# A change to a kernel

A Trainium2 kernel in raw Bass. Each change is traced through the code before it is run; then its result is given, and at the end why.

## The inputs

From the reference program:

~~~python
kernel_name = 'mk_macaron_d4_jaxref_r8_1ab274'
~~~

The reference program's inputs, by name, type and shape:

~~~text
L0_attn_x: float32 [1, 2048, 128]
L0_attn_w_qkv: float32 [128, 384]
L0_attn_w_out: float32 [128, 128]
L0_attn_pos_bias: float32 [44, 16]
L0_attn_scale_embed: float32 [44, 8]
L0_attn_if_gain: float32 [16]
L0_ffn_w_gate: float32 [352, 128]
L0_ffn_w_up: float32 [352, 128]
L0_ffn_w_down: float32 [128, 352]
L1_attn_wq: float32 [128, 128]
L1_attn_bq: float32 [128]
L1_attn_wk: float32 [128, 128]
L1_attn_bk: float32 [128]
L1_attn_wv: float32 [128, 128]
L1_attn_bv: float32 [128]
L1_attn_wo: float32 [128, 128]
L1_attn_bo: float32 [128]
L1_ffn_wqkv: float32 [2, 128, 1536]
L1_ffn_q_scale: float32 [2, 64]
L1_ffn_k_scale: float32 [2, 64]
L1_ffn_wo: float32 [2, 512, 128]
L1_ffn_ln_g: float32 [2, 128]
L1_ffn_ln_b: float32 [2, 128]
L1_ffn_w1: float32 [2, 128, 682]
L1_ffn_b1: float32 [2, 682]
L1_ffn_w2: float32 [2, 341, 128]
L1_ffn_b2: float32 [2, 128]
L2_attn_Wq: float32 [128, 128]
L2_attn_bq: float32 [128]
L2_attn_Wk: float32 [128, 128]
L2_attn_bk: float32 [128]
L2_attn_Wv: float32 [128, 128]
L2_attn_bv: float32 [128]
L2_attn_Wo: float32 [128, 128]
L2_attn_bo: float32 [128]
L2_ffn_w_router: float32 [8, 128]
L2_ffn_w1: float32 [128, 2048]
L2_ffn_w2: float32 [2048, 128]
L3_attn_Wq: float32 [128, 128]
L3_attn_bq: float32 [128]
L3_attn_Wk: float32 [128, 128]
L3_attn_bk: float32 [128]
L3_attn_Wv: float32 [128, 128]
L3_attn_bv: float32 [128]
L3_attn_Wp: float32 [128, 128]
L3_attn_bp: float32 [128]
L3_attn_rel_bias_table: float32 [32, 16]
L3_ffn_Wr: float32 [128, 8]
L3_ffn_br: float32 [8]
L3_ffn_W1: float32 [8, 128, 512]
L3_ffn_b1: float32 [8, 512]
L3_ffn_W2: float32 [8, 512, 128]
L3_ffn_b2: float32 [8, 128]
~~~

## The kernel

This version passes the check below. Parts that the changes do not touch are left out, as marked.

~~~python
from contextlib import ExitStack
import numpy as np
import concourse.bass as bass
from concourse import mybir
ALU = mybir.AluOpType
ACT = mybir.ActivationFunctionType
AXX = mybir.AxisListType.X
F32 = mybir.dt.float32
BF16 = mybir.dt.bfloat16
I32 = mybir.dt.int32
N = 2048
NT = 16
OFFS = list(range(41)) + [128, 48, 192]
NJ = len(OFFS)
PAD = 192
NEG = -1.0e30
MAGIC = 1.5 * 2.0 ** 22
SPLIT = 2.0 ** 22 + 1.0
NSTAGE = 12
START = 0
def const_arrays():
    f = np.float32
    c = {}
    ident = np.eye(128, dtype=f)
    shift = np.zeros((128, 128), f)
    shift[np.arange(127), np.arange(1, 128)] = 1
    carry = np.zeros((128, 128), f)
    carry[127, 0] = 1
    blk = (np.arange(128)[:, None] // 8 == np.arange(16)[None, :]).astype(f)
    blk8 = (np.arange(128)[:, None] // 8 == np.arange(128)[None, :] // 8).astype(f)
    c["c_mats"] = np.concatenate([ident, ident[::-1], shift, carry, blk, blk8], axis=1)
    sel = np.zeros((2, 3, 16, 2, 128), f)
    for k in range(2):
        for h in range(16):
            sel[k, :, h, k, 8 * h:8 * h + 8] = 1
    c["c_sel"] = sel.reshape(96, 256)
    t = np.arange(128)[:, None, None] + 128 * np.arange(2)[None, :, None]
    c["c_lmask"] = np.where(t < np.array(OFFS)[None, None, :], f(NEG), f(0)).astype(f).reshape(128, 2 * NJ)
    p = np.arange(128)[:, None]
    k = np.arange(192)[None, :] - 64
    d = p - k
    band = np.where((d >= 0) & (d <= 64), f(0), f(NEG)).astype(f)
    first = np.where(k < 0, f(NEG), band).astype(f)
    c["c_band"] = np.concatenate([band, first], axis=1)
    half = np.arange(0, 64, 2, dtype=f)
    inv = (f(1) / np.power(f(10000), half / f(64))).astype(f)
    fr = np.arange(N, dtype=f)[:, None] * inv[None, :]
    base = (half + f(0.4 * 64)) / f(1.4 * 64)
    power = (np.arange(N, dtype=f) - f(N // 2)) / f(32)
    sc = np.power(base[None, :], power[:, None]).astype(f)
    co, si = np.cos(fr), np.sin(fr)
    rt = np.stack([np.concatenate([co * sc, co * sc], 1), np.concatenate([-si * sc, si * sc], 1),
                   np.concatenate([co / sc, co / sc], 1), np.concatenate([-si / sc, si / sc], 1)], 1)
    c["c_rot"] = np.ascontiguousarray(rt.astype(f).reshape(NT, 128, 256).transpose(1, 0, 2)).reshape(128, NT * 256)
    idx = (f(np.pi / 2) * np.arange(1, N + 1, dtype=f) / f(N)).astype(f)
    scs = np.stack([np.sin(idx), np.cos(idx)], 1).astype(f)
    c["c_sc"] = np.ascontiguousarray(scs.reshape(NT, 128, 2).transpose(1, 0, 2)).reshape(128, 32)
    lt = (np.arange(8)[None, :] < np.arange(8)[:, None]).astype(f).reshape(1, 64)
    eye = np.eye(8, dtype=f).reshape(1, 64)
    c["c_lt"] = np.repeat(np.concatenate([lt, eye], 1), 128, 0)
    ang = np.arange(N, dtype=f)[None, :] * (f(1) / np.power(f(10000), np.arange(0, 8, 2, dtype=f) / f(8))).astype(f)[:, None]
    co, si = np.cos(ang).astype(f), np.sin(ang).astype(f)
    c["c_rot8"] = np.tile(np.stack([np.concatenate([co, co]), np.concatenate([-si, si])], 1), (16, 1, 1)).astype(f)
    n = np.arange(0, 256)
    big = 16 + (np.log(np.maximum(n, 1).astype(f) / f(16)) / f(np.log(8.0)) * f(16)).astype(np.int32)
    bucket = np.where(n < 16, n, np.minimum(big, 31))
    hot = np.zeros((32, 2, 384), f)
    neg = np.zeros((16, 2, 384), f)
    for y in range(383):
        for v, dl in ((0, 255 - y), (1, y - 127)):
            if dl >= 0:
                hot[bucket[dl], v, y] += 1
                hot[31, v, y] -= 1
            else:
                neg[:, v, y] = NEG
    c["c_hot"] = hot.reshape(32, 768)
    c["c_neg"] = neg.reshape(16, 768)
    return c
class Queue:
    def __init__(self, sem):
        self.sem, self.count, self.items, self.waited = sem, 0, [], {}
    def wait(self, *tokens):
        for t in tokens:
            if not t:
                continue
            if isinstance(t, list):
                self.wait(*t)
            elif self.waited.get(t[0].num, 0) < t[1]:
                self.waited[t[0].num] = t[1]
                self.items.append(lambda e, t=t: e.wait_ge(t[0], t[1]))
    def do(self, fn, *tokens):
        self.wait(*tokens)
        self.count += 1
        self.items.append(lambda e: fn(e).then_inc(self.sem, 1))
        return (self.sem, self.count)
    def now(self):
        return (self.sem, self.count) if self.count else None
    def tt(self, o, a, b, op, *w):
        return self.do(lambda e: e.tensor_tensor(o, a, b, op), *w)
    def ts(self, o, a, s1, s2, op0, op1, *w):
        if op1 is None:
            return self.do(lambda e: e.tensor_scalar(o, a, s1, None, op0), *w)
        return self.do(lambda e: e.tensor_scalar(o, a, s1, s2, op0, op1), *w)
    def stt(self, o, a, s, b, op0, op1, *w):
        return self.do(lambda e: e.scalar_tensor_tensor(o, a, s, b, op0, op1), *w)
    def red(self, o, a, op, *w, neg=None, mag=None):
        return self.do(lambda e: e.tensor_reduce(o, a, AXX, op, negate=neg, apply_absolute_value=mag), *w)
    def copy(self, o, a, *w):
        return self.do(lambda e: e.tensor_copy(o, a), *w)
    def act(self, o, a, f, *w, bias=0.0, scale=1.0, acc=None):
        return self.do(lambda e: e.activation(o, a, f, bias=bias, scale=scale, accum_out=acc), *w)
    def fill(self, o, v, *w):
        return self.do(lambda e: e.memset(o, v), *w)
    def recip(self, o, a, *w):
        return self.do(lambda e: e.reciprocal(o, a), *w)
    def mm(self, parts, *w):
        def fn(e):
            for o, l, r, a, z in parts:
                last = e.matmul(o, l, r, start=a, stop=z, skip_group_check=True)
            return last
        return self.do(fn, *w)
    def tr(self, parts, ident, *w):
        def fn(e):
            for o, a in parts:
                k = a.shape[0]
                last = e.transpose(o, a, ident[0:k, 0:k])
            return last
        return self.do(fn, *w)
class DmaSem:
    def __init__(self, sem):
        self.sem, self.count = sem, 0
    def load(self, q, o, a, *w):
        q.wait(*w)
        self.count += 16
        q.items.append(lambda e: e.dma_start(o, a).then_inc(self.sem, 16))
        return (self.sem, self.count)
class Arena:
    def __init__(self, t, size):
        self.t, self.size, self.at = t, size, 0
    def f32(self, *shape, parts=128):
        n = int(np.prod(shape))
        a = self.t[0:parts, self.at:self.at + n]
        self.at += n + (n & 1)
        assert self.at <= self.size, ("arena", self.at, self.size)
        return shaped(a, shape)
    def bf16(self, *shape, parts=128):
        n = int(np.prod(shape))
        m = (n + 1) // 2
        a = self.t[0:parts, self.at:self.at + m].bitcast(BF16)
        self.at += m + (m & 1)
        assert self.at <= self.size, ("arena", self.at, self.size)
        return shaped(a[:, 0:n], shape)
def shaped(a, shape):
    if len(shape) == 1:
        return a
    names = "abcd"[:len(shape)]
    return a.rearrange("p (%s) -> p %s" % (" ".join(names), " ".join(names)),
                       **{x: s for x, s in zip(names[1:], shape[1:])})
def bc(a, shape, *at):
    for x in at:
        a = a.unsqueeze(x)
    return a.broadcast_to(list(shape))
class Prog:
    pass
def build(nc, I, out, scr, stop=NSTAGE):
    ctx = ExitStack()
    with ctx:
        def sb(name, n):
            return ctx.enter_context(nc.sbuf_tensor(name, [128, n], F32))
        def sem(name):
            return ctx.enter_context(nc.semaphore(name))
        g = Prog()
        g.I, g.scr = I, scr
        g.X = shaped(sb("X", 2048)[:, :], (NT, 128))
        g.XN = shaped(sb("XN", 2048)[:, :], (NT, 128))
        g.XT = sb("XT", 2052)
        g.C = sb("C", 128 * 4 + 16 + 128)
        g.identb = ctx.enter_context(nc.sbuf_tensor("identb", [128, 128], BF16))
        g.st = shaped(sb("st", 96)[:, :], (NT, 6))
        g.mv = shaped(sb("mv", 32)[:, :], (NT, 2))
        g.rs = sb("rs", 16)
        g.half = sb("halves", 16)
        g.wr = Arena(sb("WR", 4200), 4200)
        g.ar = Arena(sb("AR", 41500), 41500)
        ps = ctx.enter_context(nc.psum_tensor("ps", [128, 4096], F32))
        g.ps = ps
        g.bank = [ps[:, 512 * b:512 * b + 512] for b in range(8)]
        g.free = [None] * 8
        V, A, G, P, S = (Queue(sem(n)) for n in ("s_dve", "s_act", "s_pool", "s_pe", "s_sp"))
        g.V, g.A, g.G, g.P, g.S = V, A, G, P, S
        g.l0_ready = False
        g.d_x, g.d_c, g.d_w, g.d_out, g.d_scr, g.d_w2 = (
            DmaSem(sem(n)) for n in ("d_x", "d_c", "d_w", "d_out", "d_scr", "d_w2"))
        g.d_st = [DmaSem(sem("d_st%d" % i)) for i in range(2)]
        g.d_ms = [DmaSem(sem("d_ms%d" % i)) for i in range(4)]
        g.d_ps = [DmaSem(sem("d_ps%d" % i)) for i in range(2)]
        g.d_h, g.d_r, g.d_b = (DmaSem(sem(n)) for n in ("d_h", "d_r", "d_b"))
        g.t_x = g.d_x.load(S, g.X, I["L0_attn_x"])
        g.t_c = g.d_c.load(S, g.C[:, :], I["c_mats"])
        g.ident, g.anti, g.shift, g.carry = (g.C[:, 128 * i:128 * i + 128] for i in range(4))
        g.blk = g.C[:, 512:528]
        g.blk8 = g.C[:, 528:656]
        g.t_half = V.fill(g.half[:, :], -0.5)
        V.copy(g.identb[:, :], g.ident, g.t_c)
        barrier(g)
        stages = [l0_ffn, l0_attn, l0_ffn, l1_ffn, l1_attn, l1_ffn,
                  l2_ffn, l2_attn, l2_ffn, l3_ffn, l3_attn, l3_ffn]
        for n in range(START, stop):
            g.ar.at = 0
            g.stage = n
            stages[n](g)
            barrier(g)
        t = g.d_out.load(S, out, g.X, g.V.now(), g.A.now(), g.G.now())
        S.wait(t, *[(d.sem, d.count) for d in [g.d_scr] + g.d_ps])
        block = ctx.enter_context(nc.Block())
        @block.vector
        def _(e):
            for f in V.items:
                f(e)
        @block.scalar
        def _(e):
            for f in A.items:
                f(e)
        @block.gpsimd
        def _(e):
            for f in G.items:
                f(e)
        @block.tensor
        def _(e):
            for f in P.items:
                f(e)
        @block.sync
        def _(e):
            for f in S.items:
                f(e)
        assert max(q.count for q in (V, A, G, P, S)) < 60000
def barrier(g):
    tokens = [q.now() for q in (g.V, g.A, g.G, g.P)]
    for q in (g.V, g.A, g.G, g.P, g.S):
        q.wait(*tokens)
    g.free = [None] * 8
def normalize(g, src, dst, *w):
    V, G = g.V, g.G
    ts = [V.do(lambda e, i=i: e.bn_stats(g.st[:, i, :], src[:, i, :]), *w) for i in range(NT)]
    for i in range(NT):
        t = V.do(lambda e, i=i: e.bn_aggr(g.mv[:, i, :], g.st[:, i, :]), ts[i])
    t = V.ts(g.rs[:, :], g.mv[:, :, 1], 1e-5, None, ALU.add, None, t)
    t = G.tt(g.rs[:, :], g.rs[:, :], g.half[:, :], ALU.pow, t, g.t_half)
    return [V.ts(dst[:, i, :], src[:, i, :], g.mv[:, i, 0:1], g.rs[:, i:i + 1], ALU.subtract, ALU.mult, t)
            for i in range(NT)]
def turn(g, src, dst, ready, scale=None, bias=None, shifted=False, banks=(0, 1)):
    A, V, P = g.A, g.V, g.P
    out = []
    for c in range(4):
        b = banks[c % len(banks)]
        t = P.tr([(g.bank[b][:, 128 * k:128 * k + 128], src[:, 4 * c + k, :]) for k in range(4)],
                 g.ident, g.free[b], ready[4 * c:4 * c + 4])
        cols = slice(512 * c, 512 * c + 512)
        if shifted:
            a = A.act(dst[0:64, cols], g.bank[b][0:64, :], ACT.Copy, t)
            v = V.copy(dst[64:128, 512 * c + 1:512 * c + 513], g.bank[b][64:128, :], t)
            g.free[b] = [a, v]
            out.append([a, v])
        elif scale is not None:
            g.free[b] = A.act(dst[:, cols], g.bank[b], ACT.Identity, t, scale=scale, bias=bias)
            out.append(g.free[b])
        else:
            g.free[b] = A.act(dst[:, cols], g.bank[b], ACT.Copy, t)
            out.append(g.free[b])
    return out
def quant(g, dst, src, ng, m, *w):
    V, G = g.V, g.G
    a, b, c, s, r = m
    sh = [128, ng, 16]
    ai = c.bitcast(I32)
    t = V.red(s, src, ALU.max, *w, mag=True)
    t1 = V.ts(r, s, (1.0 / 6.0) * (1.0 + 2.0 ** -22), 1e-12, ALU.mult, ALU.max, t)
    ts = V.ts(s, s, 1.0 / 6.0, 1e-12, ALU.mult, ALU.max, t)
    t = V.recip(r, r, t1)
    t = V.tt(a, src, bc(r, sh, 2), ALU.mult, t)
    t2 = V.stt(b, a, SPLIT, a, ALU.mult, ALU.subtract, t)
    t3 = g.A.act(c, a, ACT.Abs, t)
    t3 = V.ts(ai, c, 1.0, None, ALU.is_lt, None, t3)
    t2 = V.stt(b, a, SPLIT, b, ALU.mult, ALU.subtract, t2)
    t4 = V.ts(a, a, MAGIC, -MAGIC, ALU.add, ALU.add, t2, t3)
    t = V.do(lambda e: e.copy_predicated(b, ai, a), t4)
    return V.tt(dst, b, bc(s, sh, 2), ALU.mult, t, ts)
def l0_ffn(g):
    V, A, G, P, S = g.V, g.A, g.G, g.P, g.S
    ar = g.ar
    if not g.l0_ready:
        g.l0_ready = True
        g.wr.at = 0
        g.wgu = g.wr.f32(704)
        g.wdt = g.wr.f32(3, 128)
        W = ar.f32(1120)
        wq = W[:, 0:768].rearrange("p (a b) -> p a b", a=6)
        tz = V.fill(W[:, 0:768], 0.0)
        for k, name in ((0, "L0_ffn_w_gate"), (1, "L0_ffn_w_up")):
            for m in range(3):
# ... lines 301 to 315 left out
        ar.at = 0
    H = ar.f32(2, 4, 352)
    SG = ar.f32(2, 352)
    HT = ar.f32(2, 3, 512)
# ... lines 320 to 327 left out
    tT = turn(g, g.XN, g.XT, tx)
# ... lines 329 to 354 left out
        parts = []
# ... lines 356 to 369 left out
def l0_attn(g):
    V, A, G, P, S = g.V, g.A, g.G, g.P, g.S
    ar = g.ar
    I = g.I
    W = ar.f32(512)
# ... lines 375 to 381 left out
    QT = ar.f32(2048)
    KT = ar.f32(PAD + 2048)
    VT = ar.f32(PAD + 2048)
    NPR, LS, LT = 12, 4, 8
    PR = ar.f32(7, 512)
    PV = ar.f32(8, 512)
    PR = [PR[:, i, :] for i in range(7)] + [g.XN[:, 4 * i:4 * i + 4, :].rearrange("p a b -> p (a b)") for i in range(4)]
    PV = [PV[:, i, :] for i in range(8)] + [g.XT[:, 512 * i:512 * i + 512] for i in range(4)]
    S8 = ar.f32(6, 512)
    SM = ar.f32(4, NJ, 16)
    mx = ar.f32(4, 16)
    sm = ar.f32(4, 16)
    EP = ar.bf16(4, NJ, 3, 16)
    ET = ar.bf16(2, NJ // 2, 512, parts=96)
    YT = ar.f32(512)
# ... lines 397 to 402 left out
    tw = g.d_w.load(S, sel32, I["c_sel"])
# ... lines 404 to 413 left out
    tT = turn(g, g.XN, g.XT, tn)
    tq = []
    for c in range(4):
        for k, dst, o in ((0, QT, 0), (1, KT, PAD), (2, VT, PAD)):
# ... lines 418 to 423 left out
    g.free[2] = g.free[3] = [g.free[2], g.free[3]]
# ... lines 425 to 430 left out
        def product(j):
            s = f["npr"] % 11
            f["npr"] += 1
            q = G if s % 4 == 3 else V
            o = PAD + 512 * c - OFFS[j]
            made[j] = s, q.tt(PR[s], QT[:, 512 * c:512 * c + 512], KT[:, o:o + 512], ALU.mult,
                              tq[:c + 1], tk, prf[s])
        def gather(j, first, last):
            gr, b = j // 8, j // 8 % 2
            s, t = made[j]
            p = 32 * ((j % 8) // 2)
            prf[s] = P.mm([(g.bank[b][p:p + 32, :], W2[:, j, :], PR[s], j % 2 == 0, j % 2 == 1)],
                          t, g.free[b] if first else None, tW)
            if last:
                n = 128 if gr < 5 else 64
                g.free[b] = A.act(S8[0:n, gr, :], g.bank[b][0:n, :], ACT.Copy, prf[s], s8f[gr])
                ts8[c, gr] = g.free[b]
        js = []
        for gr in range(6):
# ... lines 450 to 461 left out
        def lift(k):
            v = g.ps[:, 1024:1024 + 704]
            parts = [(v[:, 128 * gr:min(704, 128 * gr + 128)],
                      S8[0:128 if gr < 5 else 64, gr, 128 * k:128 * k + 128]) for gr in range(6)]
            t = P.tr(parts, g.ident, [ts8[c, gr] for gr in range(6)], g.free[2])
            for gr in range(6):
                s8f[gr] = t
            t = V.tt(SM[:, k, :, :].rearrange(flat), v, posb.rearrange(flat), ALU.add, t, f["sm"], tw)
            g.free[2] = t
            if c == 0 and k < 2:
                t = V.tt(SM[:, k, :, :], SM[:, k, :, :], bc(lmask[:, k, :], [128, NJ, 16], 2), ALU.add, t)
            tkn[k] = V.red(mx[:, k, :], SM[:, k, :, :].rearrange("p j h -> p h j"), ALU.max, t)
        def expo(k):
            t = V.tt(SM[:, k, :, :], SM[:, k, :, :], bc(mx[:, k, :], [128, NJ, 16], 1), ALU.subtract, tkn[k])
            tkn[k] = A.act(SM[:, k, :, :], SM[:, k, :, :], ACT.Exp, t)
        def norm(k):
            t = V.red(sm[:, k, :], SM[:, k, :, :].rearrange("p j h -> p h j"), ALU.add, tkn[k])
            t = V.recip(sm[:, k, :], sm[:, k, :], t)
            t = V.tt(sm[:, k, :], sm[:, k, :], gain, ALU.mult, t)
            t = V.tt(SM[:, k, :, :], SM[:, k, :, :], bc(sm[:, k, :], [128, NJ, 16], 1), ALU.mult, t)
            tkn[k] = A.act(EP[:, k, :, 0, :], SM[:, k, :, :], ACT.Copy, t, f["ep"])
        def split(k):
            t = G.tt(SM[:, k, :, :], SM[:, k, :, :], EP[:, k, :, 0, :], ALU.subtract, tkn[k])
            t1 = A.act(EP[:, k, :, 1, :], SM[:, k, :, :], ACT.Copy, t)
            tkn[k] = G.tt(EP[:, k, :, 2, :], SM[:, k, :, :], EP[:, k, :, 1, :], ALU.subtract, t, t1)
        def drop(n):
            v = g.bank[4].bitcast(BF16)[0:96, 0:512]
            t = P.tr([(v[:, 128 * k:128 * k + 128], EP[:, k, 2 * n:2 * n + 2, :, :].rearrange("p a b c -> p (a b c)"))
                      for k in range(4)], g.identb, [tkn[k] for k in range(4)], g.free[4])
            g.free[4] = tet[c, n] = A.act(ET[:, c % 2, n, :], v, ACT.Copy, t, etf[c % 2])
            if n == 21:
                f["sm"] = [tkn[k] for k in range(4)]
                f["ep"] = t
# ... lines 495 to 521 left out
        def through(j):
            s = j % NPR
            pvf[s - 1] = P.mm([(g.bank[7], W[:, 384:512], PV[s - 1], j == 1, j == NJ - 1)], pair[j],
                              g.free[7] if j == 1 else None)
        def close():
            t = A.act(YT, g.bank[7], ACT.Copy, pvf[(NJ - 1) % NPR - 1], f["yt"])
            g.free[7] = t
            f["yt"] = P.tr([(g.bank[4][:, 128 * k:128 * k + 128], YT[:, 128 * k:128 * k + 128]) for k in range(4)],
                           g.ident, t, g.free[4])
            xs = g.X[:, 4 * c:4 * c + 4, :].rearrange("p a b -> p (a b)")
            g.free[4] = V.tt(xs, g.bank[4], xs, ALU.add, f["yt"])
# ... lines 533 to 543 left out
def weave(*lists):
    order = sorted((a + (b - a) * (i + 0.5) / len(x), k, i) for k, (x, a, b) in enumerate(lists) for i in range(len(x)))
    for _, k, i in order:
        lists[k][0][i]()
def l1_ffn(g):
    V, A, G, P, S = g.V, g.A, g.G, g.P, g.S
    ar = g.ar
    I = g.I
# ... lines 552 to 556 left out
    tb = g.d_b.load(S, b32, I["c_band"])
    tband = V.copy(band, b32, tb)
    mark = ar.at
    XF = g.XN
    tx = tn
    for l in range(2):
        ar.at = mark
        g.wr.at = 0
        WQ = g.wr.f32(1536)
        WO = g.wr.f32(4, 128)
# ... lines 567 to 569 left out
        LG = g.wr.f32(2)
        B2 = g.wr.f32(128)
        QS = g.wr.f32(4, 64)
# ... lines 573 to 580 left out
        tw = g.d_w2.load(S, QS, I["h_qs"][l])
        KTA = ar.f32(4, 64 + 2048)
        rq = ar.f32(NT, 256)
        QK = ar.f32(3, 1024)
        T2 = ar.f32(1024)
        SQ = ar.f32(1024)
        QT = ar.f32(3, 4, 128)
        VS = ar.f32(7, 512)
        VP = ar.f32(8, 512, parts=64)
        rn = ar.f32(4, 16)
        nb = ar.f32(2, 8)
        rs = ar.f32(3, 8)
        PB = ar.f32(3, 8, 192)
        PT = ar.f32(2, 8, 128)
        PTP = ar.f32(2, 8, 128, parts=64)
        OT = ar.f32(2, 4, 128)
# ... lines 597 to 599 left out
        tT = turn(g, XF, g.XT, tx, shifted=True)
        nbk = [0]
        def bank():
            b = 4 + nbk[0] % 4
            nbk[0] += 1
            return b
# ... lines 606 to 609 left out
        def proj(i, j):
            b = bank()
            t = P.mm([(g.bank[b], g.XT[:, 128 * i:128 * i + 128], WQ[:, 512 * j:512 * j + 512], True, True)],
                     g.free[b], tT[i // 4], tT[max(0, i * 128 - 1) // 512], tz, tw)
            if j < 2:
                sq = A.act(SQ[:, 512 * j:512 * j + 512], g.bank[b], ACT.Square, t, last["sq"])
                tpr[i, j] = b, t, sq
            else:
                tv1 = A.act(VS[:, i % 7, :], g.bank[b], ACT.Copy, t, vfree[i % 7])
                tv2 = V.copy(VP[:, i % 8, :], g.bank[b][64:128, :], tv1, vpfree[i % 8], tz)
                g.free[b] = tv[i] = [tv1, tv2]
        def proj_q(i):
            proj(i, 0)
        def proj_k(i):
            proj(i, 1)
        def proj_v(i):
            proj(i, 2)
# ... lines 627 to 651 left out
        def turn_q(i):
            b = bank()
            t = P.tr([(g.bank[b][:, 128 * k:128 * k + 128], QK[:, i % 3, 128 * k:128 * k + 128]) for k in range(4)],
                     g.ident, g.free[b], qkr[i])
            qkfree[i % 3] = t
            g.free[b] = tqt[i] = A.act(QT[:, i % 3, :, :].rearrange("p a b -> p (a b)"), g.bank[b], ACT.Copy, t,
                                       qtfree[i % 3])
        def turn_k(i):
            b = bank()
            t = P.tr([(g.bank[b][:, 128 * k:128 * k + 128], QK[:, i % 3, 512 + 128 * k:640 + 128 * k]) for k in range(4)],
                     g.ident, g.free[b], qkr[i])
            qkfree[i % 3] = t
            g.free[b] = tkt[i] = A.act(KTA[:, :, 64 + 128 * i:192 + 128 * i],
                                       g.bank[b].rearrange("p (a b) -> p a b", a=4), ACT.Copy, t)
        def place():
            return {h: g.bank[2 * (h % 2) + h // 4][:, 192 * (h // 2 % 2):192 * (h // 2 % 2) + 192] for h in range(8)}
# ... lines 668 to 684 left out
        def exps(i, heads):
            where = place()
            for h in heads:
                te[i] = A.act(PB[:, i % 3, h, :], where[h], ACT.Exp,
                              tnb[i], pbfree[i % 3], scale=rn[:, i % 4, h:h + 1], bias=nb[:, i % 2, h:h + 1],
                              acc=rs[:, i % 3, h:h + 1])
            last["s"] = nbfree[i % 2] = rnfree[i % 4] = te[i]
        def exps0(i):
            exps(i, (0, 1, 2))
        def exps1(i):
            exps(i, (3, 4, 5))
        def exps2(i):
            exps(i, (6, 7))
        def divide(i):
            t = V.recip(rs[:, i % 3, :], rs[:, i % 3, :], te[i])
            tp[i] = V.tt(PB[:, i % 3, :, :], PB[:, i % 3, :, :], bc(rs[:, i % 3, :], [128, 8, 192], 2), ALU.mult, t)
# ... lines 701 to 714 left out
        def turn_weights0(i):
            turn_weights(i, 0)
        def turn_weights1(i):
            turn_weights(i, 1)
# ... lines 719 to 733 left out
        def outward(i):
            b = bank()
            t = P.mm([(g.bank[b][:, 0:128], OT[:, i % 2, k, :], WO[:, k, :], k == 0, k == 3) for k in range(4)],
                     tot[i], g.free[b])
            otfree[i % 2] = t
            g.free[b] = V.tt(XF[:, i, :], g.bank[b][:, 0:128], XF[:, i, :], ALU.add, t, tT)
            return g.free[b]
# ... lines 741 to 748 left out
        ar.at = mark
        H2 = ar.f32(NT, 128)
        GS = ar.f32(2, 512)
        HT = ar.f32(3, 2048)
# ... lines 753 to 767 left out
        tT = turn(g, H2, g.XT, ti, scale=LG[:, 0:1], bias=LG[:, 1:2])
# ... lines 769 to 771 left out
        for c in range(4):
            th[c] = []
            for m in range(3):
                r = min(128, 341 - 128 * m)
                b = 2 + 2 * (n % 2)
                rh = g.XT[:, 512 * c:512 * c + 512]
                t1 = P.mm([(g.bank[b + 1][0:r, :], W1[:, 341 + 128 * m:341 + 128 * m + r], rh, True, True)], tT[c], g.free[b + 1])
                t0 = P.mm([(g.bank[b][0:r, :], W1[:, 128 * m:128 * m + r], rh, True, True)], g.free[b])
                t1 = A.act(GS[0:r, n % 2, :], g.bank[b + 1][0:r, :], ACT.Gelu, t1, gf[n % 2], bias=B1[0:r, 3 + m:4 + m])
# ... lines 781 to 787 left out
            for k in range(4):
                i = 4 * c + k
                for m in range(3):
                    r = min(128, 341 - 128 * m)
                    parts.append((g.bank[6 + c % 2][:, 128 * k:128 * k + 128], HT[0:r, m, 128 * i:128 * i + 128],
                                  W2[0:r, m, :], m == 0, m == 2))
            t = P.mm(parts, th[c], g.free[6 + c % 2])
            xs = XF[:, 4 * c:4 * c + 4, :].rearrange("p a b -> p (a b)")
            g.free[6 + c % 2] = V.tt(xs, g.bank[6 + c % 2], xs, ALU.add, t, tb2)
        barrier(g)
        tx = [None] * 16
    V.stt(g.X, XF, 0.5, g.X, ALU.mult, ALU.add)
def attn8(g, pre, names, scale, causal):
    V, A, G, P, S = g.V, g.A, g.G, g.P, g.S
    ar = g.ar
    I = g.I
    W = ar.f32(6 if causal else 4, 128)
    bqk = ar.f32(4 if causal else 2)
    bvb = ar.f32(2, 128)
    for k in range(len(names)):
        g.d_w.load(S, W[:, k, :], I[pre + names[k]])
    g.d_w.load(S, bqk, I[pre + "bqk"])
    tw = g.d_w.load(S, bvb, I[pre + "bvo"])
    SK = ar.bf16(2, 2, 4, 2048)
    VV = ar.f32(NT, 16, 9)
    AO = g.XN
    MX = ar.f32(2, 4, 4, 4)
    MN = ar.f32(2, 16)
    MR = ar.f32(2, 16)
    MP = ar.bf16(2, 3, 16)
    MT = ar.bf16(2, 512)
    OT = ar.f32(2, 512)
    RD = ar.f32(2, 4, 4)
    thb = None
    if causal:
        HBB = ar.bf16(4, 16, 256)
        antib = ar.bf16(128)
        V.copy(antib, g.anti)
    mark = ar.at
    F = ar.f32(2, 512)
    R = ar.f32(2, 512)
    CP = ar.bf16(2, 3, 512)
    if causal:
        F2 = ar.f32(2, 512)
        HB = ar.f32(16, 256)
        g.wr.at = 0
        ROT = g.wr.f32(2, 2048)
        trot = g.d_r.load(S, ROT, I["c_rot8"])
    tn = normalize(g, g.X, g.XN)
    tT = turn(g, g.XN, g.XT, tn)
    ff = [None] * 2
    tscr = []
    for c in range(4):
        for k in range(2):
            b = 2 + k
            n = (2 * c + k) % 2
            t = P.mm([(g.bank[b], W[:, k, :], g.XT[:, 512 * c:512 * c + 512], True, True)], g.free[b], tT[c], tw)
            t = A.act(F[:, n, :], g.bank[b], ACT.Identity, t, ff[n], bias=bqk[:, k:k + 1])
            g.free[b] = t
            if causal:
                t2 = P.mm([(g.bank[b + 4], W[:, 4 + k, :], g.XT[:, 512 * c:512 * c + 512], True, True)],
                          g.free[b + 4])
                t2 = A.act(F2[:, n, :], g.bank[b + 4], ACT.Identity, t2, ff[n], bias=bqk[:, 2 + k:3 + k])
                g.free[b + 4] = t2
                t = V.tt(F[:, n, :], F[:, n, :], ROT[:, 0, 512 * c:512 * c + 512], ALU.mult, t, trot)
                t2 = V.tt(F2[:, n, :], F2[:, n, :], ROT[:, 1, 512 * c:512 * c + 512], ALU.mult, t2)
                t = V.tt(F[:, n, :], F[:, n, :], F2[:, n, :], ALU.add, t, t2)
            t1 = A.act(CP[:, n, 0, :], F[:, n, :], ACT.Copy, t)
            t = V.tt(R[:, n, :], F[:, n, :], CP[:, n, 0, :], ALU.subtract, t1)
            t2 = A.act(CP[:, n, 1, :], R[:, n, :], ACT.Copy, t)
            t = V.tt(CP[:, n, 2, :], R[:, n, :], CP[:, n, 1, :], ALU.subtract, t2)
            ff[n] = g.d_ps[n].load(S, g.scr["parts"][k, :, :, 512 * c:512 * c + 512].rearrange("a p t -> p a t"),
                                 CP[:, n, :, :], t)
            tscr.append(ff[n])
    tov = G.fill(VV[:, :, :, 8:9], 1.0)
    tvv = []
    for i in range(NT):
        b = 4 + i % 2
        t = P.mm([(g.bank[b][:, 0:128], g.XT[:, 128 * i:128 * i + 128], W[:, 2, :], True, True)], g.free[b], tT[i // 4])
        g.free[b] = V.tt(VV[:, i, :, 0:8], g.bank[b][:, 0:128].rearrange("p (h d) -> p h d", h=16),
                         bvb[:, 0, :].rearrange("p (h d) -> p h d", h=16), ALU.add, t, tw)
        tvv.append(g.free[b])
    if causal:
        hot = ar.f32(768, parts=32)
        neg = ar.f32(768, parts=16)
        tab = ar.f32(16, parts=32)
        g.d_b.load(S, hot, I["c_hot"])
        g.d_b.load(S, neg, I["c_neg"])
        t = g.d_b.load(S, tab, I["L3_attn_rel_bias_table"])
        t0 = P.mm([(g.bank[6][0:16, 0:384], tab, hot[:, 0:384], True, True)], t, g.free[6])
        t1 = P.mm([(g.bank[7][0:16, 0:384], tab, hot[:, 384:768], True, True)], g.free[7])
        t0 = V.tt(neg[:, 0:384], neg[:, 0:384], g.bank[6][0:16, 0:384], ALU.add, t0)
        t1 = V.tt(neg[:, 384:768], neg[:, 384:768], g.bank[7][0:16, 0:384], ALU.add, t1)
        g.free[6], g.free[7] = t0, t1
        t = g.d_scr.load(S, g.scr["bias"], neg, t0, t1)
        S.wait(t)
        src = g.scr["bias"]
        t = None
        for v in (1, 0):
            for h in range(16):
                ap = bass.AP(src.tensor, src.offset + h * 768 + v * 384, [[1, 128], [1, 256]])
                tl = g.d_h.load(S, HB[:, h, :], ap, t)
            t = thb = A.act(HBB[:, 3 * (1 - v), :, :], HB, ACT.Copy, tl)
            if v:
                t = V.tt(HB, HB, HBB[:, 0, :, :], ALU.subtract, t)
                t = A.act(HBB[:, 1, :, :], HB, ACT.Copy, t)
                t = V.tt(HBB[:, 2, :, :], HB, HBB[:, 1, :, :], ALU.subtract, t)
        thb = [t, thb]
    tall = [tscr[-1], tscr[-2]]
    PAIRS = [(0, 0), (0, 1), (1, 0), (1, 1), (0, 2), (2, 0), (1, 2), (2, 1), (2, 2)]
    tones, tzero = [], []
    for s in range(2):
        tones.append(V.fill(SK[64:67, s, 1, :, :], 1.0))
    tload = {}
    skf = [None, None]
    def load(gr):
        s = gr % 2
        S.wait(*tall, skf[s])
        S.wait(tones[s])
        for kind in range(2):
            for n, pr in enumerate(PAIRS):
                row = 8 * n if n < 8 else 67
                src = g.scr["parts"][kind, pr[kind], 32 * gr:32 * gr + 32, :].rearrange("(h d) t -> d h t", d=8)
                t = g.d_st[s].load(S, SK[row:row + 8, s, kind, :, :], src)
        tload[gr] = [t, V.fill(SK[64:67, s, 0, :, :].rearrange("p a b -> p (a b)").bitcast(F32), 0.0, skf[s])]
    barrier(g)
    ar.at = mark
    PB = ar.f32(4, 1024)
    load(0)
    load(1)
    mxf, mpf, otf = [None] * 2, [None] * 2, [None] * 2
    pbf = [None] * 4
    r1 = [0]
    npb = [0]
    tm = {}
    tpv = {}
    stages = [(gr, qc) for gr in range(4) for qc in range(4)]
    def max_parts(n, st):
        qc = stages[n][1]
        i = 4 * qc + st % 4
        keys = 128 * (i + 1) if causal else N
        return [(n, st, kc) for kc in range((keys + 511) // 512)]
    def max_step(n, st, kc):
        gr, qc = stages[n]
        s = gr % 2
        h, i = st // 4, 4 * qc + st % 4
        keys = 128 * (i + 1) if causal else N
        w = min(512, keys - 512 * kc)
        b = 5 + r1[0] % 3
        r1[0] += 1
        near = []
        if causal:
            lo, hi = max(128 * (i - 1), 512 * kc), min(128 * (i + 1), 512 * kc + w)
            if hi > lo:
                near = [(g.bank[b][:, lo - 512 * kc:hi - 512 * kc], antib,
                         HBB[:, 3, 4 * gr + h, lo - 128 * (i - 1):hi - 128 * (i - 1)], False, True)]
        parts = [(g.bank[b][:, 0:w], SK[0:75, s, 0, h, 128 * i:128 * i + 128],
                  SK[0:75, s, 1, h, 512 * kc:512 * kc + w], True, not near)]
        t = P.mm(parts + near, g.free[b], tload[gr], thb)
        g.free[b] = V.red(MX[:, n % 2, h, st % 4, kc:kc + 1], g.bank[b][:, 0:w], ALU.max, t, mxf[n % 2])
    def max_rows(n):
        gr, qc = stages[n]
        s = gr % 2
        q = n % 2
        last = V.now()
        if causal:
            nk = qc + 1
        else:
            nk = 4
        mv = MX[:, q, :, :, 0:nk].rearrange("p h i k -> p (h i) k")
        t = V.red(MN[:, q, :], mv, ALU.max, last, neg=True)
        mxf[q] = t
        t = V.copy(MP[:, q, 0, :], MN[:, q, :], t, mpf[q])
        t = V.tt(MR[:, q, :], MN[:, q, :], MP[:, q, 0, :], ALU.subtract, t)
        t = V.copy(MP[:, q, 1, :], MR[:, q, :], t)
        t = V.tt(MP[:, q, 2, :], MR[:, q, :], MP[:, q, 1, :], ALU.subtract, t)
        b = 5 + r1[0] % 3
        r1[0] += 1
# ... lines 966 to 970 left out
        g.free[b] = t
# ... lines 972 to 975 left out
    O = 4
    def exp_step(n, kt, us):
        gr, qc = stages[n]
        s = gr % 2
        lo = 0
        if causal:
            if kt > 4 * qc + 3:
                return
            lo = max(0, 128 * (kt - 4 * qc))
        w = 512 - lo
        for u in us:
            b = 2 * u
            ts = []
            for k in range(2):
                h = 2 * u + k
                o = g.bank[b + k][:, lo:512]
                near = []
                if causal:
                    a, z = max(128 * kt, 512 * qc), min(128 * kt + 256, 512 * qc + 512)
                    if z > a:
                        near = [(g.bank[b + k][:, a - 512 * qc:z - 512 * qc], antib,
                                 HBB[:, m, 4 * gr + h, a - 128 * kt:z - 128 * kt], False, m == 2)
                                for m in range(3)]
                ts.append(P.mm([(o, SK[0:75, s, 1, h, 128 * kt:128 * kt + 128],
                                 SK[0:75, s, 0, h, 512 * qc + lo:512 * qc + 512], True, not near)] + near,
                               g.free[b + k], tm[n], tload[gr], thb))
            x = npb[0] % 4
            npb[0] += 1
            src = g.ps[:, 512 * b:512 * b + 1024].rearrange("p (a b) -> p a b", a=2)[:, :, lo:512]
            dst = PB[:, x, :].rearrange("p (a b) -> p a b", a=2)[:, :, lo:512]
            te = A.act(dst, src, ACT.Exp, ts, pbf[x], scale=scale)
            g.free[b] = g.free[b + 1] = te
            pend.append((n, kt, u, x, te, lo))
    pend = []
    def pv():
        n, kt, u, x, te, lo = pend.pop(0)
        gr, qc = stages[n]
        last = (4 * qc + 3) if causal else NT - 1
        parts = []
        for k in range(2):
            h = 2 * u + k
            parts.append((g.bank[O][32 * h:32 * h + 9, lo:512], VV[:, kt, 4 * gr + h, :],
                          PB[:, x, 512 * k + lo:512 * k + 512], kt == 0, kt == last))
        t = P.mm(parts, te, g.free[O] if kt == 0 else None, tvv, tov)
        pbf[x] = t
        if kt == last and u == 1:
            finish(n, t)
    def finish(n, t):
        gr, qc = stages[n]
        q = n % 2
        if qc == 3:
            skf[gr % 2] = t
        t = V.copy(OT[:, q, :], g.bank[O], t, otf[q])
        g.free[O] = t
        b = 5 + r1[0] % 3
        r1[0] += 1
        t = P.tr([(g.bank[b][:, 128 * k:128 * k + 128], OT[:, q, 128 * k:128 * k + 128]) for k in range(4)],
                 g.ident, t, g.free[b])
        otf[q] = t
        v = g.bank[b].rearrange("p (i h d) -> p i h d", i=4, h=4)
        t = V.recip(RD[:, q, :, :], v[:, :, :, 8], t)
        for i in range(4):
            g.free[b] = V.tt(AO[:, 4 * qc + i, 32 * gr:32 * gr + 32].rearrange("p (h d) -> p h d", h=4),
                             v[:, i, :, 0:8], bc(RD[:, q, i, :], [128, 4, 8], 2), ALU.mult, t)
        if qc == 3 and gr + 2 < 4:
            load(gr + 2)
    V.fill(g.bank[O], 0.0)
    g.free[O] = V.now()
    lead = 40
    steps = [(n, kt, u) for n in range(16) for kt in range(4 * stages[n][1] + 4 if causal else 16) for u in range(2)]
    ahead = []
    at = 0.0
    for n in range(16):
        size = 2.0 * (4 * stages[n][1] + 4 if causal else 16)
        items = [x for st in range(16) for x in max_parts(n, st)]
        ahead += [(at + size * (k + 1) / len(items), max_step, x) for k, x in enumerate(items)]
        at += size
        ahead.append((at, max_rows, (n,)))
    done = 0
    def run_ahead(to):
        nonlocal done
        while done < len(ahead) and ahead[done][0] <= to:
            ahead[done][1](*ahead[done][2])
            done += 1
    run_ahead(lead)
    for j, x in enumerate(steps):
        exp_step(x[0], x[1], [x[2]])
        run_ahead(lead + j + 0.5)
        if len(pend) > 2:
            pv()
        run_ahead(lead + j + 1)
    while pend:
        pv()
    tao = [V.now()] * NT
    tb = G.tt(g.X, g.X, bc(bvb[:, 1, :], [128, NT, 128], 1), ALU.add, tw)
    tT = turn(g, AO, g.XT, tao)
    for c in range(4):
        b = 2 + c % 2
        t = P.mm([(g.bank[b][:, 128 * k:128 * k + 128], g.XT[:, 512 * c + 128 * k:512 * c + 128 * k + 128], W[:, 3, :],
                   True, True) for k in range(4)], tT[c], g.free[b])
        xs = g.X[:, 4 * c:4 * c + 4, :].rearrange("p a b -> p (a b)")
        g.free[b] = V.tt(xs, g.bank[b], xs, ALU.add, t, tb)
def l1_attn(g):
    attn8(g, "L1a_", ("wq", "wk", "wv", "wo"), 0.25, False)
def l3_attn(g):
    attn8(g, "L3a_", ("wq", "wk", "wv", "wo", "wqr", "wkr"), 8.0 ** -0.5, True)
def l2_attn(g):
    V, A, G, P, S = g.V, g.A, g.G, g.P, g.S
    ar = g.ar
    I = g.I
    W = ar.f32(4, 128)
# ... lines 1087 to 1092 left out
    g.d_w.load(S, bb, I["L2a_bb"])
    tw = g.d_w.load(S, sc, I["c_sc"])
    QT = ar.f32(2048)
    KV = ar.f32(2, 256)
    VO = ar.f32(NT, 130)
    KS = ar.f32(NT, 2, 128)
    R4 = ar.f32(2, 144)
    T1 = ar.f32(2, 144)
    T3 = ar.f32(2, 144)
    tn = normalize(g, g.X, g.XN)
    tT = turn(g, g.XN, g.XT, tn)
    to = G.fill(VO[:, :, 128:130], 1.0)
    tq = []
    for c in range(4):
        b = 2 + c % 2
        t = P.mm([(g.bank[b], W[:, 0, :], g.XT[:, 512 * c:512 * c + 512], True, True)], tT[c], g.free[b], tw)
        g.free[b] = A.act(QT[:, 512 * c:512 * c + 512], g.bank[b], ACT.Relu, t, bias=bq[:, 0:1])
        tq.append(g.free[b])
    kvf = [None, None]
    tk = []
    for i in range(NT):
        b = 4 + i % 2
        t = P.mm([(g.bank[b][:, 0:256], g.XT[:, 128 * i:128 * i + 128],
                   W[:, 1:3, :].rearrange("p a b -> p (a b)"), True, True)], g.free[b], tT[i // 4])
        t1 = V.tt(KV[:, i % 2, 0:128], g.bank[b][:, 0:128], bb[:, 0, :], ALU.add, t, kvf[i % 2])
        t2 = V.tt(VO[:, i, 0:128], g.bank[b][:, 128:256], bb[:, 1, :], ALU.add)
        g.free[b] = t2
# ... lines 1120 to 1137 left out
        g.free[b] = t
# ... lines 1139 to 1144 left out
    tb = G.tt(g.X, g.X, bc(bb[:, 2, :], [128, NT, 128], 1), ALU.add, tn, tw)
    g.P.wait(tk)
    tT = turn(g, g.XN, g.XT, tao)
    for c in range(4):
# ... lines 1149 to 1152 left out
        g.free[b] = V.tt(xs, g.bank[b], xs, ALU.add, t, tb)
def moe(g, nf, top2):
    V, A, G, P, S = g.V, g.A, g.G, g.P, g.S
    ar = g.ar
    I = g.I
# ... lines 1158 to 1160 left out
    WR = ar.f32(8)
    BR = ar.f32(8)
    LT = ar.f32(2, 8, 8)
    g.d_w.load(S, WR, I[pre + "wr"])
    g.d_w.load(S, BR, I[pre + "br"]) if not top2 else None
    tw = g.d_w.load(S, LT, I["c_lt"])
    if not top2:
        B1 = ar.f32(8, nf)
        B2 = ar.f32(128, parts=8)
        GT = ar.f32(2048, parts=8)
        g.d_w.load(S, B1, I[pre + "b1"])
        tw = g.d_w.load(S, B2, I[pre + "b2"])
# ... lines 1173 to 1175 left out
    HT = ar.f32(nf, 2048)
    L = ar.f32(NT, 8)
    L2 = ar.f32(NT, 8)
    m = ar.f32(NT)
    BE = ar.f32(NT, 64)
    TM = ar.f32(NT, 64)
    tn = normalize(g, g.X, g.XN)
    tT = turn(g, g.XN, g.XT, tn)
# ... lines 1184 to 1190 left out
    g.free[2] = t
# ... lines 1192 to 1264 left out
    parts = []
# ... lines 1266 to 1276 left out
    g.free[b] = txs[4 * c + 3]
def l2_ffn(g):
    moe(g, 2, True)
def l3_ffn(g):
    moe(g, 4, False)
def lay_out(x):
# ... lines 1283 to 1290 left out
    o["h_se"] = np.ascontiguousarray(np.tile(a["L0_attn_scale_embed"].T, (16, 1)))
# ... lines 1292 to 1305 left out
    for pre, src, names, tr in (("L1a_", "L1_attn_", ("wq", "wk", "wv", "wo"), True),
                                ("L3a_", "L3_attn_", ("Wq", "Wk", "Wv", "Wp"), False),
                                ("L2a_", "L2_attn_", ("Wq", "Wk", "Wv", "Wo"), True)):
# ... lines 1309 to 1334 left out
def program(nc, arrays, stop=NSTAGE):
    named, I = {}, {}
    for name, v in arrays.items():
        named["in_" + name] = v
        I[name] = nc.dram_tensor("in_" + name, v.shape, mybir.dt.from_np(v.dtype), kind="ExternalInput").ap()
    out = nc.dram_tensor("out_0", (128, NT, 128), F32, kind="ExternalOutput").ap()
    scr = {"parts": nc.dram_tensor("scr_parts", (2, 3, 128, 2048), BF16, kind="Internal").ap(),
           "bias": nc.dram_tensor("scr_bias", (16, 768), F32, kind="Internal").ap()}
    build(nc, I, out, scr, stop)
    return named
def kernel(**inputs):
    import concourse.bacc as _bacc
    from concourse.bass_utils import run_bass_kernel_spmd as _run
    nc = _bacc.Bacc("TRN2", target_bir_lowering=False, num_devices=1)
    named = program(nc, lay_out(inputs))
    r = _run(nc, [named], core_ids=[0])
    got = r.results[0]["out_0"]
    return np.ascontiguousarray(got.transpose(1, 0, 2)).reshape(1, N, 128)
~~~

## The check

Each version is built for the chip and then run in the instruction-level simulator with its race detector on. The run must end, and the outputs must be finite and agree with the reference within bounds. A version can fail by a data race, a semaphore race, a deadlock, NaN or inf, wrong values, a read of memory that it has not written, or a refusal by the build. The simulator fills memory that was never written with NaN and refuses most reads of bytes that still belong to an earlier tile. The race detector takes semaphore waits and drains, with what follows from them, as order. Queue order serves between TensorE's matmuls and transposes, except in the row-tile case below; on another engine it does not order a compute instruction's write after an earlier compute instruction's read, whatever the distance. It also counts as data races, when nothing orders them, two engines on one PSUM bank and 32-partition quadrant, reads included; two matmuls from different row tiles of one tiling mode into one bank and quadrant; and two Pool instructions in which different Q7 cores both read or both write the same 16 partitions, the cores being counted from each operand's start partition. A wait on an engine's compute instruction covers its earlier compute instructions. Most reads of SBUF or PSUM bytes last written under another tensor's name are refused, padding included.

## Change 1, to the kernel above

~~~diff
--- before.py
+++ after.py
@@ -18,6 +18,7 @@
 SPLIT = 2.0 ** 22 + 1.0
 NSTAGE = 12
 START = 0
+ONES = float(np.frombuffer(np.array([0x3F803F80], np.uint32).tobytes(), np.float32)[0])
 def const_arrays():
     f = np.float32
     c = {}
@@ -193,7 +194,7 @@
             DmaSem(sem(n)) for n in ("d_x", "d_c", "d_w", "d_out", "d_scr", "d_w2"))
         g.d_st = [DmaSem(sem("d_st%d" % i)) for i in range(2)]
         g.d_ms = [DmaSem(sem("d_ms%d" % i)) for i in range(4)]
-        g.d_ps = [DmaSem(sem("d_ps%d" % i)) for i in range(2)]
+        g.d_ps = [DmaSem(sem("d_ps%d" % i)) for i in range(4)]
         g.d_h, g.d_r, g.d_b = (DmaSem(sem(n)) for n in ("d_h", "d_r", "d_b"))
         g.t_x = g.d_x.load(S, g.X, I["L0_attn_x"])
         g.t_c = g.d_c.load(S, g.C[:, :], I["c_mats"])
@@ -241,13 +242,26 @@
     g.free = [None] * 8
 def normalize(g, src, dst, *w):
     V, G = g.V, g.G
-    ts = [V.do(lambda e, i=i: e.bn_stats(g.st[:, i, :], src[:, i, :]), *w) for i in range(NT)]
-    for i in range(NT):
-        t = V.do(lambda e, i=i: e.bn_aggr(g.mv[:, i, :], g.st[:, i, :]), ts[i])
-    t = V.ts(g.rs[:, :], g.mv[:, :, 1], 1e-5, None, ALU.add, None, t)
-    t = G.tt(g.rs[:, :], g.rs[:, :], g.half[:, :], ALU.pow, t, g.t_half)
-    return [V.ts(dst[:, i, :], src[:, i, :], g.mv[:, i, 0:1], g.rs[:, i:i + 1], ALU.subtract, ALU.mult, t)
-            for i in range(NT)]
+    ready = {}
+    out = []
+    def statistics(c):
+        tiles = range(4 * c, 4 * c + 4)
+        ts = [V.do(lambda e, i=i: e.bn_stats(g.st[:, i, :], src[:, i, :]), *w) for i in tiles]
+        for i, t in zip(tiles, ts):
+            t = V.do(lambda e, i=i: e.bn_aggr(g.mv[:, i, :], g.st[:, i, :]), t)
+        cols = slice(4 * c, 4 * c + 4)
+        t = V.ts(g.rs[:, cols], g.mv[:, cols, 1], 1e-5, None, ALU.add, None, t)
+        ready[c] = G.tt(g.rs[:, cols], g.rs[:, cols], g.half[:, cols], ALU.pow, t, g.t_half)
+    def apply(c):
+        for i in range(4 * c, 4 * c + 4):
+            out.append(V.ts(dst[:, i, :], src[:, i, :], g.mv[:, i, 0:1], g.rs[:, i:i + 1], ALU.subtract, ALU.mult,
+                            ready[c]))
+    statistics(0)
+    for c in range(1, 4):
+        statistics(c)
+        apply(c - 1)
+    apply(3)
+    return out
 def turn(g, src, dst, ready, scale=None, bias=None, shifted=False, banks=(0, 1)):
     A, V, P = g.A, g.V, g.P
     out = []
@@ -824,23 +838,28 @@
         antib = ar.bf16(128)
         V.copy(antib, g.anti)
     mark = ar.at
-    F = ar.f32(2, 512)
-    R = ar.f32(2, 512)
-    CP = ar.bf16(2, 3, 512)
+    ring = 3 if causal else 4
+    F = ar.f32(ring, 512)
+    R = ar.f32(ring, 512)
+    CP = ar.bf16(ring, 3, 512)
+    tones = []
+    for s in range(2):
+        for kind, v in ((1, ONES), (0, 0.0)):
+            tones.append(G.fill(SK[64:67, s, kind, :, :].rearrange("p a b -> p (a b)").bitcast(F32), v, G.now()))
     if causal:
-        F2 = ar.f32(2, 512)
+        F2 = ar.f32(ring, 512)
         HB = ar.f32(16, 256)
         g.wr.at = 0
         ROT = g.wr.f32(2, 2048)
         trot = g.d_r.load(S, ROT, I["c_rot8"])
     tn = normalize(g, g.X, g.XN)
     tT = turn(g, g.XN, g.XT, tn)
-    ff = [None] * 2
+    ff = [None] * ring
     tscr = []
     for c in range(4):
         for k in range(2):
             b = 2 + k
-            n = (2 * c + k) % 2
+            n = (2 * c + k) % ring
             t = P.mm([(g.bank[b], W[:, k, :], g.XT[:, 512 * c:512 * c + 512], True, True)], g.free[b], tT[c], tw)
             t = A.act(F[:, n, :], g.bank[b], ACT.Identity, t, ff[n], bias=bqk[:, k:k + 1])
             g.free[b] = t
@@ -859,19 +878,19 @@
             ff[n] = g.d_ps[n].load(S, g.scr["parts"][k, :, :, 512 * c:512 * c + 512].rearrange("a p t -> p a t"),
                                  CP[:, n, :, :], t)
             tscr.append(ff[n])
-    tov = G.fill(VV[:, :, :, 8:9], 1.0)
+    tall = tscr[-ring:]
+    tov = G.fill(VV[:, :, :, 8:9], 1.0, G.now())
     tvv = []
-    for i in range(NT):
+    def project_v(i):
         b = 4 + i % 2
         t = P.mm([(g.bank[b][:, 0:128], g.XT[:, 128 * i:128 * i + 128], W[:, 2, :], True, True)], g.free[b], tT[i // 4])
         g.free[b] = V.tt(VV[:, i, :, 0:8], g.bank[b][:, 0:128].rearrange("p (h d) -> p h d", h=16),
                          bvb[:, 0, :].rearrange("p (h d) -> p h d", h=16), ALU.add, t, tw)
         tvv.append(g.free[b])
     if causal:
-        hot = ar.f32(768, parts=32)
-        neg = ar.f32(768, parts=16)
-        tab = ar.f32(16, parts=32)
-        g.d_b.load(S, hot, I["c_hot"])
+        xn = g.XN.rearrange("p a b -> p (a b)")
+        hot, neg, tab = xn[0:32, 0:768], xn[0:16, 768:1536], xn[0:32, 1536:1552]
+        g.d_b.load(S, hot, I["c_hot"], tT)
         g.d_b.load(S, neg, I["c_neg"])
         t = g.d_b.load(S, tab, I["L3_attn_rel_bias_table"])
         t0 = P.mm([(g.bank[6][0:16, 0:384], tab, hot[:, 0:384], True, True)], t, g.free[6])
@@ -893,30 +912,27 @@
                 t = A.act(HBB[:, 1, :, :], HB, ACT.Copy, t)
                 t = V.tt(HBB[:, 2, :, :], HB, HBB[:, 1, :, :], ALU.subtract, t)
         thb = [t, thb]
-    tall = [tscr[-1], tscr[-2]]
     PAIRS = [(0, 0), (0, 1), (1, 0), (1, 1), (0, 2), (2, 0), (1, 2), (2, 1), (2, 2)]
-    tones, tzero = [], []
-    for s in range(2):
-        tones.append(V.fill(SK[64:67, s, 1, :, :], 1.0))
     tload = {}
     skf = [None, None]
     def load(gr):
         s = gr % 2
         S.wait(*tall, skf[s])
-        S.wait(tones[s])
+        S.wait(tones[2 * s + 1])
         for kind in range(2):
             for n, pr in enumerate(PAIRS):
                 row = 8 * n if n < 8 else 67
                 src = g.scr["parts"][kind, pr[kind], 32 * gr:32 * gr + 32, :].rearrange("(h d) t -> d h t", d=8)
                 t = g.d_st[s].load(S, SK[row:row + 8, s, kind, :, :], src)
-        tload[gr] = [t, V.fill(SK[64:67, s, 0, :, :].rearrange("p a b -> p (a b)").bitcast(F32), 0.0, skf[s])]
-    barrier(g)
-    ar.at = mark
-    PB = ar.f32(4, 1024)
+        tload[gr] = [t, tones[2 * s + 1]] if gr < 2 else [
+            t, G.fill(SK[64:67, s, 0, :, :].rearrange("p a b -> p (a b)").bitcast(F32), 0.0, skf[s])]
+    PB = HB.rearrange("p a b -> p (a b)").rearrange("p (a b) -> p a b", a=4) if causal else ar.f32(4, 1024)
     load(0)
+    for i in range(NT):
+        project_v(i)
     load(1)
     mxf, mpf, otf = [None] * 2, [None] * 2, [None] * 2
-    pbf = [None] * 4
+    pbf = [thb] * 4
     r1 = [0]
     npb = [0]
     tm = {}
@@ -1041,7 +1057,6 @@
             load(gr + 2)
     V.fill(g.bank[O], 0.0)
     g.free[O] = V.now()
-    lead = 40
     steps = [(n, kt, u) for n in range(16) for kt in range(4 * stages[n][1] + 4 if causal else 16) for u in range(2)]
     ahead = []
     at = 0.0
@@ -1057,13 +1072,15 @@
         while done < len(ahead) and ahead[done][0] <= to:
             ahead[done][1](*ahead[done][2])
             done += 1
-    run_ahead(lead)
+    def lead(j):
+        return min(40, 9 + 2.75 * j if causal else 33 + j / 4)
+    run_ahead(lead(0))
     for j, x in enumerate(steps):
         exp_step(x[0], x[1], [x[2]])
-        run_ahead(lead + j + 0.5)
+        run_ahead(lead(j) + j + 0.5)
         if len(pend) > 2:
             pv()
-        run_ahead(lead + j + 1)
+        run_ahead(lead(j) + j + 1)
     while pend:
         pv()
     tao = [V.now()] * NT
~~~

### Trace

1. Hunks, in diff order.
- `ONES`: an fp32 whose bits are 0x3F803F80, two bf16 1.0 values.
- `g.d_ps` grows from 2 to 4 DMA semaphores.
- `normalize` runs in four groups of 4 tiles; the `pow` on G works on `g.rs[:, cols]`.
- `F`, `R`, `CP`, `F2` get `ring` slots (3 causal, 4 otherwise); four G fills of `SK[64:67]` give `tones`.
- `ff` and `n` follow `ring`; `tall = tscr[-ring:]`; `tov` waits on `G.now()`; the V projection becomes `project_v` (banks 4, 5).
- `hot`, `neg`, `tab` move into `g.XN`; the `hot` load waits on `tT`.
- The V fills, `barrier(g)` and `ar.at = mark` go; `PB` aliases `HB` (causal) or is new; `pbf = [thb] * 4`.
- `project_v` runs between `load(0)` and `load(1)`; `lead` becomes a function.

2. Space in `ar`, fp32 words, limit 41500. Causal: W 768, bqk 4, bvb 256, SK 16384, VV 2304, MX 128, MN 32, MR 32, MP 48, MT 512, OT 1024, RD 32, HBB 8192, antib 64 give 29780. F 1536, R 1536, CP 2304, F2 1536, HB 4096 bring it to 40788 words, 163152 of 166000 bytes. Non-causal: 21266 plus F 2048, R 2048, CP 3072, PB 4096 is 32530. Both fit.

3. `normalize`. Does `apply(c)` read `rs` early? It waits on `ready[c]`, which waits on the V add, which follows the `bn_aggr` chain. The four `pow` instructions use disjoint columns, and all operands start at partition 0, so each Q7 core keeps its own 16 partitions. `out` comes back in tile order 0 to 15.

4. The `tones` fills. They start at partition 64, so a different core counts as writer than in the 128-partition Pool work. Each carries `G.now()`, and so does `tov`. The first `pow` after them waits on `t` and `g.t_half` only, but it touches `rs` and `half`, other bytes than `SK`. The refill for gr 2 and 3 waits on `skf[s]`, a P token later than every matmul reading that slot. For gr < 2, `tload[gr]` carries `tones[2 * s + 1]`, which covers the ones fill before it.

5. The ring. Causal: trips 0 to 7 use n = 0, 1, 2, 0, 1, 2, 0, 1; `tscr[-3:]` holds the last store of slots 2, 0, 1. Non-causal: `tscr[-4:]` holds slots 0 to 3. Reuse of slot n waits on `ff[n]` in the first `A.act`, so each semaphore has one DMA in flight. `S.wait(*tall, ...)` puts all stores to `parts` before the loads.

6. `hot`, `neg`, `tab` in `XN`. The `hot` load waits on `tT`, the A copies behind the transposes that read `XN`; the sync queue issues `neg` and `tab` after that wait. The matmul waits on the third `d_b` count, all three loads. The later `AO` writes follow `exp_step`, which waits on `thb`, downstream of the `d_h` loads, `S.wait(t)` and the matmuls on `hot`. `PB` over `HB`: the Exp waits on `pbf[x] = thb`, whose A token is the last read of `HB` and covers the earlier V reads through the chain into the second `d_h` round.

7. What the removed barrier did: it ordered every queue and reset `g.free`. Without it `g.free` keeps live tokens. Banks 0 and 1 hold the copies of `turn`, banks 2 and 3 the Identity activations, 5 the last `project_v` add, 6 and 7 the causal tokens; `exp_step` and `max_step` wait on `g.free[b]`. Those close.

8. Bank 4. `O = 4`, and `V.fill(g.bank[O], 0.0)` carries no token. Its V neighbour before it: for gr < 2 `load` now emits no V instruction, so it directly follows `project_v(15)`, which reads bank 5, and `project_v(14)`, with b = 4, whose `V.tt(VV[:, i, :, 0:8], g.bank[b][:, 0:128]...` reads bank 4. Is the matmul write into bank 4 ordered before the fill? The add for i = 14 waits on its matmul token in the V queue, so yes. Is the V read of columns 0:128 ordered before the V write of 0:512? V would need a wait on its own semaphore or on something downstream of the add for i = 14. The add for i = 15 waits on `t` and `tw`; its matmul waits on `g.free[5]`, the add for i = 13, and on `tT[3]`. Nothing there follows i = 14. In the old code `barrier(g)` made V wait on `V.now()` between the projection and this fill. The check states that queue order on an engine other than TensorE does not order a write after an earlier read, whatever the distance. The pair is therefore unordered: a write-after-read on PSUM bank 4, first met in `l1_attn`, stage 4.

9. `lead`, non-causal. Stage 0 has size 32, so `max_rows(0)` sits at 32.0 and `lead(0) = 33` sets `tm[0]` before the first `exp_step`. Stage n begins at j = 32n; `max_rows(n)` sits at 32(n+1); the reach before it is `lead(j-1) + j`, at least 32n + 33. That suffices.

10. `lead`, causal. Sizes are 8, 16, 24, 32. `max_rows(0)` at 8 is under 9. Stage 1 starts at j = 8: `lead(7) = 28.25`, reach 36.25, need 24. Stage 2 at j = 24: reach 64, need 48. Stage 3 at j = 48: reach 88, need 80. Does `max_step` of stage 8 (position just above 160) find `tload[2]`? It is reached at j about 120; `load(2)` is emitted near j = 82. For the non-causal case position 256 is reached at j about 216 and `load(2)` comes near j = 130. The lines of `max_rows` that set `tm` and write `SK` rows 64:67 are left out.

11. `antib` is written by `V.copy(antib, g.anti)` with its token dropped. The matmul reading it waits on `thb`, whose V token is later, and a wait on an engine's compute instruction covers its earlier compute instructions. `VV` readers wait on `tvv` and `tov`; `tvv` is full before the first `pv`.

12. Weighing. Space, the ring, the aliases and the emission order close. One fault stands: the unguarded `V.fill(g.bank[O], 0.0)` against the read of bank 4 in `project_v(14)`. It depends on no timing, since no semaphore path joins the two on any schedule, and it comes before any later attention work. The forecast is a data race on PSUM bank 4 in `l1_attn`.

Verdict before the run: it fails with a data race (chance of passing: 10 in 100).

### Result

The version failed with a data race.

~~~text
RaceCondition: Serialization hazard (Pool instruction with Q7 core 0 writing SBUF partitions 64-79 then Pool instruction with Q7 core 4 writing SBUF partitions 64-79): the earlier instruction is Pool instruction #356 and engine Pool is only synchronized with Pool instructions through #355 when the current instruction issues; two Q7 cores both reading, or both writing, the same 16 SBUF partitions at the same time can corrupt data and hang the Pool engine (seen on trn2 hardware). Make the Pool engine wait for the earlier instruction's completion before it issues the current one.
Earlier instruction:
I-17391 :  PL Memset wait:S[s_pool]>=350 out=[dt.float32@AR_set+2664962:[[41500, 3], [1, 4096]]] mode=Const constant=0  update:S[s_pool]++1
Current instruction:
I-17393 :  PL TensorTensor wait:S[s_dve]>=1555 out=[dt.float32@rs_set:[[16, 128], [1, 4]]] in=[dt.float32@rs_set:[[16, 128], [1, 4]], dt.float32@halves_set:[[16, 128], [1, 4]]] op=AluOpType.pow  update:S[s_pool]++1
~~~

## Trying a fix

Step 4 cleared this pair because `rs` and `SK` share no bytes, but the hazard goes by Q7 core and partition. The earlier line, Memset #356, is the last `tones` fill: 2664962 = 64 * 41500 + 770 + 8192, so s = 1, kind 0, in the non-causal layout. Its wait of 350 covers the fills before it. Starting at partition 64, core 0 writes 64-79. The current line is the `pow` of `statistics(0)`, on which core 4 writes 64-79, after only `s_dve` >= 1555. The new `tones` lines set this off. The `pow` must wait for `G.now()`; placed in `normalize`, that serves every caller. The same slip follows the gr 3 refill: `tb = G.tt(g.X, ...)` waits on `tw` only. The refill gets the wait too. Step 8's unguarded bank 4 fill also stands.

~~~diff
--- before.py
+++ after.py
@@ -252,5 +252,5 @@
         cols = slice(4 * c, 4 * c + 4)
         t = V.ts(g.rs[:, cols], g.mv[:, cols, 1], 1e-5, None, ALU.add, None, t)
-        ready[c] = G.tt(g.rs[:, cols], g.rs[:, cols], g.half[:, cols], ALU.pow, t, g.t_half)
+        ready[c] = G.tt(g.rs[:, cols], g.rs[:, cols], g.half[:, cols], ALU.pow, t, g.t_half, G.now())
     def apply(c):
         for i in range(4 * c, 4 * c + 4):
@@ -926,5 +926,5 @@
                 t = g.d_st[s].load(S, SK[row:row + 8, s, kind, :, :], src)
         tload[gr] = [t, tones[2 * s + 1]] if gr < 2 else [
-            t, G.fill(SK[64:67, s, 0, :, :].rearrange("p a b -> p (a b)").bitcast(F32), 0.0, skf[s])]
+            t, G.fill(SK[64:67, s, 0, :, :].rearrange("p a b -> p (a b)").bitcast(F32), 0.0, skf[s], G.now())]
     PB = HB.rearrange("p a b -> p (a b)").rearrange("p (a b) -> p a b", a=4) if causal else ar.f32(4, 1024)
     load(0)
@@ -1056,5 +1056,5 @@
         if qc == 3 and gr + 2 < 4:
             load(gr + 2)
-    V.fill(g.bank[O], 0.0)
+    V.fill(g.bank[O], 0.0, g.free[O])
     g.free[O] = V.now()
     steps = [(n, kt, u) for n in range(16) for kt in range(4 * stages[n][1] + 4 if causal else 16) for u in range(2)]
@@ -1085,5 +1085,5 @@
         pv()
     tao = [V.now()] * NT
-    tb = G.tt(g.X, g.X, bc(bvb[:, 1, :], [128, NT, 128], 1), ALU.add, tw)
+    tb = G.tt(g.X, g.X, bc(bvb[:, 1, :], [128, NT, 128], 1), ALU.add, tw, G.now())
     tT = turn(g, AO, g.XT, tao)
     for c in range(4):
~~~

Each Pool switch between start partitions 64 and 0 now waits for the earlier Pool instruction, and the bank 4 fill waits for the add of `project_v(14)`. Every added token belongs to an instruction already queued on the same engine, so no cycle arises, and no space or count changes. The remaining risk is a second fault left by the removed barrier, above all in the left-out lines of `max_rows`; the printed aliases and ring appear ordered. Chance of passing: 80 in 100.

The patched version passed the check.

The run confirms that with these waits the whole check passes; the patched version was not run on a chip. The patch cures the fault by real semaphore waits. Not proven singly are the waits at `V.fill(g.bank[O], 0.0, g.free[O])`, `tb` and the refill. The second to fourth `pow` and, on the printed lines, the refill did not need theirs. The first `pow` gives up its overlap with the last fill.

## Why change 1 failed

The check decides: two Pool instructions in which different Q7 cores write the same 16 partitions must be ordered, whatever the bytes. The message says that such overlap can corrupt data and hang Pool on trn2; the Trainium skill, "GPSIMD Engine Reference", states that consecutive Pool instructions are no barrier between cores. Before the change, the fills of `SK[64:67]` ran on V.

The trace in hindsight. The forecast named the right kind of failure by a wrong cause. Step 8 decided it: `V.fill(g.bank[O], 0.0)` against the read in `project_v(14)`. By the check's rule that pair is unordered, and the patched version adds `g.free[O]` to the fill; whether the pair alone is reported was not run.

Step 4 named the reported pair and closed it falsely: "it touches `rs` and `half`, other bytes than `SK`". The rule counts partitions. Step 4 also passed over `tb`, which waited on `tw` alone; the run stopped before that pair.

Step 12: "One fault stands" is false; the reported pair comes first, inside `normalize` of `l1_attn`.

Step 9 holds. Step 10 left the unprinted `max_rows` lines open. Step 11 is wrong in its reason: `thb` holds no V token, since in the round v = 0 both `t` and `thb` are the A token. The copy into `antib` is still ordered, because that A token waits on the second round of `d_h` loads, which wait on a later V token.

To carry over. When a change puts on Pool an instruction whose operand starts at another partition than operands of other Pool instructions, count the Q7 cores from each operand's start. Wherever different cores both read or both write the same 16 partitions, whether the other instruction comes before or after and not only as the next neighbour, the later one must be ordered after the earlier one by a semaphore wait, direct or through another engine, or by an explicit drain, even where the tensors differ.
